# A change to a kernel

A Trainium2 kernel in raw Bass. Each change is traced through the code before it is run; then its result is given, and at the end why.

## The inputs

From the reference program:

~~~python
kernel_name = 'mk_sandwich_d2_jaxref_r8_a6b464'
~~~

The reference program's inputs, by name, type and shape:

~~~text
L0_attn_x: float32 [8, 256, 256]
L0_attn_Wq: float32 [256, 256]
L0_attn_Wk: float32 [256, 256]
L0_attn_Wv: float32 [256, 256]
L0_attn_Wo: float32 [256, 256]
L0_ffn_Wr: float32 [64, 256]
L0_ffn_router_bias: float32 [64]
L0_ffn_affinity: float32 [64, 4]
L0_ffn_te_W1: float32 [128, 256]
L0_ffn_te_b1: float32 [128]
L0_ffn_te_W2: float32 [4, 128]
L0_ffn_te_b2: float32 [4]
L0_ffn_Wg: float32 [64, 256, 64]
L0_ffn_Wu: float32 [64, 256, 64]
L0_ffn_Wd: float32 [64, 64, 256]
L0_ffn_Sg: float32 [2, 256, 256]
L0_ffn_Su: float32 [2, 256, 256]
L0_ffn_Sd: float32 [2, 256, 256]
L1_attn_Wq: float32 [128, 256]
L1_attn_Wk: float32 [128, 256]
L1_attn_Wv: float32 [256, 256]
L1_attn_Wog: float32 [256, 256]
L1_attn_Wig: float32 [8, 256]
L1_attn_big: float32 [8]
L1_attn_Wfg: float32 [8, 256]
L1_attn_bfg: float32 [8]
L1_attn_gamma: float32 [8, 32]
L1_attn_Wout: float32 [256, 256]
L1_ffn_w_gate: float32 [256, 1024]
L1_ffn_w_up: float32 [256, 1024]
L1_ffn_w_down: float32 [1024, 256]
~~~

## The kernel

This version passes the check below. Parts that the changes do not touch are left out, as marked.

~~~python
from contextlib import ExitStack
import numpy as np
import concourse.bass as bass
from concourse import mybir
ALU = mybir.AluOpType
ACT = mybir.ActivationFunctionType
AXX = mybir.AxisListType.X
F32 = mybir.dt.float32
BF16 = mybir.dt.bfloat16
U32 = mybir.dt.uint32
P = 128
NB, T, D = 8, 256, 256
NT = NB * T // P
KC = D // P
NG = NB * T // 512
H0, HD0 = 16, 16
H1, QK1, DV1 = 8, 16, 32
E, FE, TOPK, ND = 64, 64, 4, 4
NPAIR = E // 2
NSH = 4
NI = 8
CAP = 15.0
NEG = -3.0e38
LN_EPS, HEAD_EPS = 1e-5, 1e-6
class Chain:
    def __init__(self, eng, sem, base=0):
        self.eng, self.sem, self.base, self.n = eng, sem, base, 0
    def __call__(self, ins):
        self.n += 1
        ins.then_inc(self.sem, 1)
        self.eng.wait_ge(self.sem, self.base + self.n)
def build(nc, io, out):
    ctx = ExitStack()
    with ctx:
        def sb(name, shape, dt=F32):
            return ctx.enter_context(nc.sbuf_tensor(name, shape, dt))
        def sem(name):
            return ctx.enter_context(nc.semaphore(name))
        S = [ctx.enter_context(nc.psum_tensor(f"S{i}", [P, 512], F32)) for i in range(4)]
        T0 = ctx.enter_context(nc.psum_tensor("T0", [P, 512], F32))
        T1 = ctx.enter_context(nc.psum_tensor("T1", [P, 512], F32))
        Z = ctx.enter_context(nc.psum_tensor("Z", [P, 512], F32))
        O = ctx.enter_context(nc.psum_tensor("O", [P, 512], F32))
        TB = [T0, T1]
        x_sb = sb("x_sb", [P, NT, D])
        xall = sb("xall", [P, KC, NB * T])
        ident = sb("ident", [P, P])
        identb = sb("identb", [P, P], BF16)
        mask_ts = sb("mask_ts", [P, P], BF16)
# ... lines 50 to 57 left out
        def views(name, nbytes):
            arena = sb(name, [P, nbytes // 4])
            at = [0]
            def view(shape, dt=F32):
                n = int(np.prod(shape[1:]))
                words = n if dt in (F32, U32) else (n + 1) // 2
                v = arena[0:shape[0], at[0]:at[0] + words]
                at[0] += words
                assert at[0] * 4 <= nbytes, (name, at[0] * 4)
                if dt != F32:
                    v = v.bitcast(dt)
                if len(shape) == 3:
                    v = v.rearrange("p (a b) -> p a b", b=shape[2])
                if len(shape) == 4:
                    v = v.rearrange("p (a b c) -> p a b c", b=shape[2], c=shape[3])
                return v
            def rewind():
                at[0] = 0
            return view, rewind
        view, rewind = views("attn_w", 25 * 512)
        wq0 = view([P, KC, 512])
        wk0 = view([P, KC, 512])
        wv0 = view([P, KC, D])
        wo0 = view([P, KC, D])
        wr = view([P, KC, E])
# ... lines 83 to 95 left out
        view, rewind = views("ffn_w", (96 + 12) * 1024)
# ... lines 97 to 120 left out
        rbias = sb("rbias", [P, E])
        lg_all = sb("lg_all", [P, NT, E])
        xmT = sb("xmT", [P, KC, NB])
        view, rewind = views("work", 39 * 1024)
        xn = view([P, 2, D])
        xnT = view([P, KC, T])
        tmp = view([P, 2, D])
        qT = view([P, 4, T])
        kT = view([P, 4, T])
        vaug = view([P, 2, H0, HD0 + 1])
        prob = [view([P, 2, 384]) for _ in range(2)]
        probT = [view([P, 2, 384]) for _ in range(2)]
        negmax = view([P, 2, H0])
        rden = view([P, 2, 4])
        z_sb = view([P, 2, D])
        zT = view([P, KC, T])
        xn2 = view([P, 2, D])
        xn2T = view([P, KC, T])
# ... lines 139 to 151 left out
        for _ in range(3):
# ... lines 153 to 196 left out
        names = """x_in w_a w_te w_moe w_sh w_c w_d pool_c const_done vones
            ln_mv ln_rs
            a_xn a_xt a_xtc a_qk a_q a_k a_vps a_v a_sc a_mx a_exp a_pt a_ptc a_pv a_z a_zt a_ztc a_y
            a_xn2 a_x2t a_x2c a_xall a_xm a_lg a_lgc
            t_h1 t_h1c t_lg t_sub t_exp t_td t_tT t_tx t_dom r_sub r_exp r_comb r_cT r_split sel_done
            f_gu f_sg f_cb f_h f_y f_post
            c_xn c_xt c_xtc c_qk c_q c_k c_vog c_v c_eo c_gt c_tanh c_ls c_gates c_gT c_gcol c_em
            c_sd c_dec c_w c_pv c_hv c_hr c_ho c_hoT c_hoTc c_y c_xn4 c_x4t c_xall c_ones
            d_gu d_sg d_h d_abs d_hs d_y d_x o_out
            turn_v turn_p turn_t ch0 cha chr chb chc chd chp chpa chpb chpc chpd""".split()
        s = {n: sem(n) for n in names}
        block = ctx.enter_context(nc.Block())
        def hold(eng, name):
            eng.sem_inc(s[name], 1)
        def bc(ap, shape):
            return ap.to_broadcast(shape)
        @block.sync
        def _(sp):
            sp.dma_start(x_sb[:], io["x"].rearrange("(n p) d -> p n d", p=P)).then_inc(s["x_in"], 16)
            for dst, name in ((wq0, "wq0"), (wk0, "wk0"), (wv0, "wv0"), (wo0, "wo0"), (wr, "wr")):
                sp.dma_start(dst, io[name]).then_inc(s["w_a"], 16)
            for dst, name in ((te1[:], "te1"), (te_b1[:], "te_b1"), (te2[:], "te2"), (aff[:], "aff")):
                sp.dma_start(dst, io[name]).then_inc(s["w_te"], 16)
            sp.dma_start(te_b2[:], io["te_b2"].partition_broadcast(NB)).then_inc(s["w_te"], 16)
            sp.dma_start(rbias[:], io["rbias"].partition_broadcast(P)).then_inc(s["w_te"], 16)
            for dst, name in ((wg, "wg"), (wu, "wu"), (wd, "wd"), (sg_w, "sg"), (su_w, "su"), (sd_w, "sd")):
                sp.dma_start(dst, io[name]).then_inc(s["w_moe"], 16)
            sp.wait_ge(s["a_lg"], NB)
            for dst, name in ((wq1, "wq1"), (wk1, "wk1"), (wv1, "wv1"), (wog1, "wog1"), (wo1, "wo1"),
                              (wig, "wig"), (wfg, "wfg"), (big, "big"), (bfg, "bfg")):
                sp.dma_start(dst, io[name]).then_inc(s["w_c"], 16)
            sp.dma_start(gam, io["gam"].partition_broadcast(P)).then_inc(s["w_c"], 16)
            sp.wait_ge(s["f_y"], NG)
            for dst, name in ((gate, "gate"), (up, "up"), (down, "down")):
                sp.dma_start(dst, io[name]).then_inc(s["w_d"], 16)
            for g in range(NG):
                sp.wait_ge(s["d_x"], g + 2)
                sp.dma_start(out[g * 512:(g + 1) * 512, :].rearrange("(n p) d -> p n d", p=P),
                             x_sb[:, 4 * g:4 * g + 4, :]).then_inc(s["o_out"], 16)
            sp.wait_ge(s["o_out"], 16 * NG)
        @block.gpsimd
        def _(pool):
            ch = Chain(pool, s["pool_c"])
            pool.memset(ident[:], 0.0)
            pool.memset(identb[:], 0.0)
            pool.memset(mask_ts[:], 0.0)
            pool.memset(mask_st[:], 0.0)
            pool.memset(sel1[:], 0.0)
            pool.memset(mhalf[:], -0.5)
            pool.memset(vaug, 1.0)
            ch(pool.iota(iota[:], [[1, E]], base=0, channel_multiplier=0, allow_small_or_imprecise_dtypes=True))
            for m in (ident, identb):
                pool.affine_select(out=m[:], in_=m[:], compare_op=ALU.not_equal, fill=1.0, base=0,
                                   pattern=[[-1, P]], channel_multiplier=1)
            pool.affine_select(out=mask_ts[:], in_=mask_ts[:], compare_op=ALU.is_ge, fill=NEG, base=0,
                               pattern=[[-1, P]], channel_multiplier=1)
            pool.affine_select(out=mask_st[:], in_=mask_st[:], compare_op=ALU.is_ge, fill=NEG, base=0,
                               pattern=[[1, P]], channel_multiplier=-1)
            pool.affine_select(out=sel1[:], in_=sel1[:], compare_op=ALU.not_equal, fill=1.0, base=0,
                               pattern=[[-1, H1], [0, P]], channel_multiplier=1).then_inc(s["const_done"], 1)
            def ln_event(event, cp):
                pool.wait_ge(s["ln_mv"], event + 1)
                hold(pool, "turn_p")
                cp(pool.tensor_scalar(veps[:], mv[:, :, 1], LN_EPS, None, ALU.add))
                pool.tensor_tensor(rstd[:], veps[:], mhalf[:, 0:2], ALU.pow).then_inc(s["ln_rs"], 1)
            with pool.Fori(0, NB) as b:
                cp = Chain(pool, s["chpa"], b * 3)
                for k in range(3):
                    ln_event(b * 3 + k, cp)
            cs = Chain(pool, s["chp"])
            pool.wait_ge(s["a_lgc"], NB)
            cs(pool.memset(selE, 0.0))
            cs(pool.affine_select(out=selE[:, :, 0:64], in_=selE[:, :, 0:64], compare_op=ALU.not_equal, fill=1.0,
                                  base=0, pattern=[[-2, NPAIR], [0, 64]], channel_multiplier=1))
            pool.affine_select(out=selE[:, :, 64:128], in_=selE[:, :, 64:128], compare_op=ALU.not_equal, fill=1.0,
                               base=-1, pattern=[[-2, NPAIR], [0, 64]], channel_multiplier=1).then_inc(s["sel_done"], 1)
            with pool.Fori(0, NG) as g:
                cp = Chain(pool, s["chpb"], g * 2)
                for k in range(2):
                    ln_event(3 * NB + g * 2 + k, cp)
            pool.wait_ge(s["f_post"], NG + 1)
            pool.memset(v1, 1.0)
            pool.memset(ones1, 1.0).then_inc(s["c_ones"], 1)
            base = 3 * NB + 2 * NG
            with pool.Fori(0, NB) as b:
                cp = Chain(pool, s["chpc"], b * 4)
                ln_event(base + b * 3, cp)
                pool.wait_ge(s["c_hv"], b + 1)
                hold(pool, "turn_p")
                cp(pool.tensor_scalar(hv, hv, 1.0 / DV1, HEAD_EPS, ALU.mult, ALU.add))
                pool.tensor_tensor(hv, hv, mhalf[:], ALU.pow).then_inc(s["c_hr"], 1)
                ln_event(base + b * 3 + 1, cp)
                ln_event(base + b * 3 + 2, cp)
            with pool.Fori(0, NG) as g:
                cp = Chain(pool, s["chpd"], g * 2)
                for k in range(2):
                    ln_event(base + 3 * NB + g * 2 + k, cp)
        @block.scalar
        def _(act):
            with act.Fori(0, NB) as b:
                act.wait_ge(s["a_xt"], b + 1)
                act.activation(xnT, T0[:].rearrange("p (a b) -> p a b", b=T), ACT.Copy).then_inc(s["a_xtc"], 1)
                for g in range(4):
                    act.wait_ge(s["a_qk"], b * 4 + g + 1)
                    act.activation(qT[:, g, :], S[g][:, 0:T], ACT.Copy, scale=0.25).then_inc(s["a_q"], 1)
                for u in range(8):
                    act.wait_ge(s["a_mx"], b * 8 + u + 1)
                    if u >= 2:
                        act.wait_ge(s["a_pt"], b * 8 + u - 1)
                    for r in range(2):
                        h = 2 * u + r
                        bank = S[2 * (u % 2) + r]
                        act.activation(prob[u % 2][:, r, 0:128], bank[:, 0:128], ACT.Exp, bias=negmax[:, 0, h:h + 1])
                        last = act.activation(prob[u % 2][:, r, 128:384], bank[:, 128:384], ACT.Exp,
                                              bias=negmax[:, 1, h:h + 1])
                    last.then_inc(s["a_exp"], 1)
                act.wait_ge(s["a_zt"], b + 1)
                act.activation(zT, T0[:].rearrange("p (a b) -> p a b", b=T), ACT.Copy).then_inc(s["a_ztc"], 1)
                act.wait_ge(s["a_x2t"], b + 1)
                act.activation(xn2T, T0[:].rearrange("p (a b) -> p a b", b=T), ACT.Copy).then_inc(s["a_x2c"], 1)
                act.activation(xall[:, :, bass.ds(b * T, T)], T0[:].rearrange("p (a b) -> p a b", b=T),
                               ACT.Copy).then_inc(s["a_xall"], 1)
            act.wait_ge(s["t_h1"], 1)
            act.wait_ge(s["w_te"], 96)
            act.activation(h1T[:], S[0][:, 0:NB], ACT.Gelu, bias=te_b1[:, 0:1], scale=1.0 / T).then_inc(s["t_h1c"], 1)
            act.wait_ge(s["t_sub"], 1)
            act.activation(td[:], tl[:], ACT.Exp).then_inc(s["t_exp"], 1)
            act.wait_ge(s["r_sub"], 1)
            act.activation(comb, lg, ACT.Exp).then_inc(s["r_exp"], 1)
            with act.Fori(0, NG) as g:
                for j in range(NPAIR + NSH):
# ... lines 328 to 331 left out
            with act.Fori(0, NB) as b:
                act.wait_ge(s["c_xt"], b + 1)
                act.activation(xnT, T0[:].rearrange("p (a b) -> p a b", b=T), ACT.Copy).then_inc(s["c_xtc"], 1)
                act.wait_ge(s["c_gt"], b + 1)
                act.activation(gi, S[2][0:H1, 0:T], ACT.Tanh, bias=big15, scale=1.0 / CAP)
                act.activation(gf, S[2][0:H1, T:2 * T], ACT.Tanh, bias=bfg15, scale=1.0 / CAP).then_inc(s["c_tanh"], 1)
                for g in range(2):
                    act.wait_ge(s["c_qk"], b * 2 + g + 1)
                    act.activation(q1[:, g, :], S[g][:, 0:T], ACT.Copy, scale=0.25).then_inc(s["c_q"], 1)
                act.wait_ge(s["c_vog"], b + 1)
                act.activation(eo, Z[:].rearrange("p (a b) -> p a b", b=D), ACT.Exp, scale=-1.0).then_inc(s["c_eo"], 1)
                act.wait_ge(s["c_tanh"], b * 3 + 1)
                act.activation(gf, gf, ACT.Exp, scale=-CAP).then_inc(s["c_tanh"], 1)
                act.wait_ge(s["c_tanh"], b * 3 + 2)
                act.activation(gls, gf, ACT.Ln, bias=1.0).then_inc(s["c_ls"], 1)
                act.wait_ge(s["c_gcol"], b + 1)
                act.activation(em, S[3][:, 16:32].rearrange("p (a b) -> p a b", b=H1), ACT.Exp,
# ... lines 349 to 359 left out
                act.activation(xall[:, :, bass.ds(b * T, T)], T0[:].rearrange("p (a b) -> p a b", b=T),
                               ACT.Copy).then_inc(s["c_xall"], 1)
                act.nop().then_inc(s["c_tanh"], 1)
            with act.Fori(0, NG) as g:
# ... lines 364 to 375 left out
        def _(pe):
            def transposes(src, bank):
                for t in range(2):
                    for c in range(KC):
                        last = pe.transpose(bank[:, c * T + t * P:c * T + (t + 1) * P], src[:, t, c * P:(c + 1) * P],
                                            ident[:])
                return last
            def project(dst, lhs, rhs, t):
                for c in range(KC):
                    last = pe.matmul(dst, lhs[:, c, t * P:(t + 1) * P], rhs[:, c, :], start=(c == 0), stop=(c == KC - 1))
                return last
            pe.wait_ge(s["const_done"], 1)
            pe.wait_ge(s["w_a"], 80)
            for n in ("a_xall", "f_post", "c_xall", "d_x"):
                pe.sem_inc(s[n], 1)
            with pe.Fori(0, NB) as b:
                pe.wait_ge(s["a_xn"], b + 1)
                pe.wait_ge(s["a_xall"], b + 1)
                transposes(xn, T0).then_inc(s["a_xt"], 1)
                pe.wait_ge(s["a_xtc"], b + 1)
                for g in range(4):
                    for w, o in ((wq0, 0), (wk0, T)):
                        for c in range(KC):
                            last = pe.matmul(S[g][:, o:o + T], w[:, c, g * P:(g + 1) * P], xnT[:, c, :],
                                             start=(c == 0), stop=(c == KC - 1))
                    last.then_inc(s["a_qk"], 1)
                for t in range(2):
                    last = project(O[:, t * D:(t + 1) * D], xnT, wv0, t)
                last.then_inc(s["a_vps"], 1)
                pe.wait_ge(s["a_q"], b * 4 + 4)
                pe.wait_ge(s["a_k"], b * 4 + 4)
                def scores(u):
                    if u >= 2:
                        pe.wait_ge(s["a_exp"], b * 8 + u - 1)
                    for r in range(2):
                        h = 2 * u + r
                        g, p0 = h // 4, 32 * (h % 4)
                        bank = S[2 * (u % 2) + r]
                        q, k = qT[p0:p0 + HD0, g, :], kT[p0:p0 + HD0, g, :]
                        pe.matmul(bank[:, 0:128], q[:, 0:128], k[:, 0:128], start=True, stop=False)
                        pe.matmul(bank[:, 0:128], identb[:], mask_ts[:], start=False, stop=True)
                        pe.matmul(bank[:, 128:384], q[:, 128:256], k, start=True, stop=True)
                        last = pe.matmul(bank[:, 256:384], identb[:], mask_ts[:], start=False, stop=True,
                                         skip_group_check=True)
                    last.then_inc(s["a_sc"], 1)
                def prob_transposes(u):
                    pe.wait_ge(s["a_exp"], b * 8 + u + 1)
                    if u >= 1:
                        pe.wait_ge(s["a_ptc"], b * 8 + u)
                    for r in range(2):
                        for c in range(3):
                            last = pe.transpose(TB[r][:, c * P:(c + 1) * P], prob[u % 2][:, r, c * P:(c + 1) * P],
                                                ident[:])
                    last.then_inc(s["a_pt"], 1)
                def values(u):
                    pe.wait_ge(s["a_ptc"], b * 8 + u + 1)
                    g = u // 2
                    if u % 2 == 0 and g >= 2:
                        pe.wait_ge(s["a_z"], b * 4 + g - 1)
                    for r in range(2):
                        h = 2 * u + r
                        zb, o = (Z, O)[g % 2], (h % 4) * (HD0 + 1)
                        pt = probT[u % 2][:, r, :]
                        pe.matmul(zb[:, o:o + 17], pt[:, 0:128], vaug[:, 0, h, :], start=True, stop=True)
                        pe.matmul(zb[:, o + 68:o + 85], pt[:, 128:256], vaug[:, 0, h, :], start=True, stop=False)
                        last = pe.matmul(zb[:, o + 68:o + 85], pt[:, 256:384], vaug[:, 1, h, :], start=False, stop=True)
                    last.then_inc(s["a_pv"], 1)
                pe.wait_ge(s["a_v"], b + 1)
                for u in range(10):
                    if u < 8:
                        scores(u)
                    if u >= 2:
                        values(u - 2)
                    if 1 <= u <= 8:
                        prob_transposes(u - 1)
                pe.wait_ge(s["a_z"], b * 4 + 4)
                transposes(z_sb, T0).then_inc(s["a_zt"], 1)
                pe.wait_ge(s["a_ztc"], b + 1)
                for t in range(2):
                    last = project(O[:, t * D:(t + 1) * D], zT, wo0, t)
                last.then_inc(s["a_y"], 1)
                pe.wait_ge(s["a_xn2"], b + 1)
                transposes(xn2, T0).then_inc(s["a_x2t"], 1)
                pe.wait_ge(s["a_x2c"], b + 1)
                for t in range(2):
                    last = project(Z[:, t * E:(t + 1) * E], xn2T, wr, t)
                last.then_inc(s["a_lg"], 1)
            pe.wait_ge(s["a_xm"], NB)
            pe.wait_ge(s["w_te"], 96)
            for c in range(KC):
                last = pe.matmul(S[0][:, 0:NB], te1[:, c, :], xmT[:, c, :], start=(c == 0), stop=(c == KC - 1))
            last.then_inc(s["t_h1"], 1)
            pe.wait_ge(s["t_h1c"], 1)
            pe.matmul(S[1][0:NB, 0:ND], h1T[:], te2[:], start=True, stop=True).then_inc(s["t_lg"], 1)
            pe.wait_ge(s["t_td"], 1)
            pe.transpose(S[2][0:ND, 0:NB], td[:], ident[0:NB, 0:NB]).then_inc(s["t_tT"], 1)
            pe.wait_ge(s["t_tx"], 1)
            for i in range(NB):
# ... lines 474 to 481 left out
            pe.wait_ge(s["w_moe"], 96)
            pe.wait_ge(s["a_xall"], NB + 1)
            def group_down(h, w, first, final):
                for t in range(4):
                    bank, o = (Z, O)[t // 2], (t % 2) * D
# ... lines 487 to 489 left out
            NJ = NPAIR + NSH
# ... lines 491 to 597 left out
                def down2(q):
                    pe.wait_ge(s["d_hs"], g * 2 + q + 1)
                    for j in range(4):
                        last = group_down(hs[q][:, j, :], down[:, 4 * q + j, :], q == 0 and j == 0, q == 1 and j == 3)
                    return last
# ... lines 603 to 608 left out
        def _(dve):
            def ln_stats(srcs, event, ch):
                hold(dve, "turn_v")
                for t, src in enumerate(srcs):
                    last = dve.bn_stats(st[:, t, :], src)
                ch(last)
                hold(dve, "turn_v")
                for t in range(2):
                    last = dve.bn_aggr(mv[:, t, :], st[:, t, :])
                last.then_inc(s["ln_mv"], 1)
                dve.wait_ge(s["ln_rs"], event + 1)
            def ln_apply(dsts, srcs):
                for t, (dst, src) in enumerate(zip(dsts, srcs)):
                    last = dve.tensor_scalar(dst, src, mv[:, t, 0:1], rstd[:, t:t + 1], ALU.subtract, ALU.mult)
                return last
            def tile(i):
                return x_sb[:, bass.ds(i, 1), :].squeeze(1)
            dve.wait_ge(s["x_in"], 16)
            PER = 9
            with dve.Fori(0, NB) as b:
                ch = Chain(dve, s["cha"], b * PER)
                rows = [tile(2 * b + t) for t in range(2)]
                ln_stats(rows, b * 3, ch)
                ln_apply([xn[:, t, :] for t in range(2)], rows).then_inc(s["a_xn"], 1)
                for g in range(4):
                    dve.wait_ge(s["a_q"], b * 4 + g + 1)
                    dve.tensor_copy(kT[:, g, :], S[g][:, T:2 * T]).then_inc(s["a_k"], 1)
                dve.wait_ge(s["a_vps"], b + 1)
                dve.wait_ge(s["const_done"], 1)
                dve.tensor_copy(vaug[:, :, :, 0:HD0].rearrange("p t h e -> p (t h) e"),
                                O[:].rearrange("p (h e) -> p h e", e=HD0)).then_inc(s["a_v"], 1)
                def maxima(u):
                    dve.wait_ge(s["a_sc"], b * 8 + u + 1)
                    for r in range(2):
                        h = 2 * u + r
                        bank = S[2 * (u % 2) + r]
                        dve.tensor_reduce(negmax[:, 0, h:h + 1], bank[:, 0:128], AXX, ALU.max, negate=True)
                        last = dve.tensor_reduce(negmax[:, 1, h:h + 1], bank[:, 128:384], AXX, ALU.max, negate=True)
                    last.then_inc(s["a_mx"], 1)
                def copies(u):
                    dve.wait_ge(s["a_pt"], b * 8 + u + 1)
                    for r in range(2):
                        last = dve.tensor_copy(probT[u % 2][:, r, :], TB[r][:, 0:384])
                    last.then_inc(s["a_ptc"], 1)
                def normalise(g):
                    dve.wait_ge(s["a_pv"], b * 8 + 2 * g + 2)
                    zz = (Z, O)[g % 2][:, 0:136].rearrange("p (t h e) -> p t h e", t=2, e=HD0 + 1)
                    ch(dve.reciprocal(rden, zz[:, :, :, HD0]))
                    dve.tensor_tensor(z_sb[:, :, g * 64:(g + 1) * 64].rearrange("p t (h e) -> p t h e", e=HD0),
                                      zz[:, :, :, 0:HD0], bc(rden.unsqueeze(3), [P, 2, 4, HD0]),
                                      ALU.mult).then_inc(s["a_z"], 1)
                for u in range(10):
                    if u < 8:
                        maxima(u)
                    if u >= 4 and u % 2 == 0:
                        normalise(u // 2 - 2)
                    if 1 <= u <= 8:
                        copies(u - 1)
                normalise(3)
                dve.wait_ge(s["a_y"], b + 1)
                ys = [O[:, t * D:(t + 1) * D] for t in range(2)]
                ln_stats(ys, b * 3 + 1, ch)
                ch(ln_apply([tmp[:, t, :] for t in range(2)], ys))
                both = x_sb[:, bass.ds(2 * b, 2), :]
                ch(dve.tensor_tensor(both, both, tmp, ALU.add))
                ln_stats(rows, b * 3 + 2, ch)
                ln_apply([xn2[:, t, :] for t in range(2)], rows).then_inc(s["a_xn2"], 1)
                dve.wait_ge(s["a_x2c"], b + 1)
                dve.tensor_reduce(xmT[:, :, bass.ds(b, 1)], xn2T, AXX,
                                  ALU.add).then_inc(s["a_xm"], 1)
                dve.wait_ge(s["a_lg"], b + 1)
                dve.tensor_copy(lg_all[:, bass.ds(2 * b, 2), :],
                                Z[:, 0:2 * E].rearrange("p (t e) -> p t e", e=E)).then_inc(s["a_lgc"], 1)
                assert ch.n == PER, ch.n
            ch = Chain(dve, s["chr"])
            dve.wait_ge(s["w_te"], 96)
            dve.wait_ge(s["t_lg"], 1)
            ch(dve.tensor_tensor(tl[:], S[1][0:NB, 0:ND], te_b2[:], ALU.add))
            ch(dve.tensor_reduce(tm[:], tl[:], AXX, ALU.max, negate=True))
            dve.tensor_scalar(tl[:], tl[:], tm[:, 0:1], None, ALU.add).then_inc(s["t_sub"], 1)
            dve.wait_ge(s["t_exp"], 1)
            ch(dve.tensor_reduce(tm[:], td[:], AXX, ALU.add))
            ch(dve.reciprocal(tm[:], tm[:]))
            dve.tensor_scalar(td[:], td[:], tm[:, 0:1], None, ALU.mult).then_inc(s["t_td"], 1)
            dve.wait_ge(s["t_tT"], 1)
            dve.tensor_copy(tdx, bc(S[2][0:ND, 0:NB].unsqueeze(2), [ND, NB, P])).then_inc(s["t_tx"], 1)
            dve.wait_ge(s["t_dom"], 1)
            ch(dve.tensor_scalar(dom[:].rearrange("p b e -> p (b e)"), S[3][:], 0.5, None, ALU.mult))
            dve.wait_ge(s["a_lgc"], NB)
            ch(dve.tensor_tensor(lg.rearrange("p (b t) e -> p b t e", t=2),
                                 lg_all[:].rearrange("p (b t) e -> p b t e", t=2),
# ... lines 700 to 708 left out
            ch(dve.tensor_copy(topf[:], topi[:]))
            dve.tensor_tensor(lg, lg, bc(rmx[:].unsqueeze(2), [P, NT, E]), ALU.subtract).then_inc(s["r_sub"], 1)
            iob = bc(iota[:].unsqueeze(1), [P, NT, E])
            for k in range(TOPK):
# ... lines 713 to 732 left out
            last.then_inc(s["r_split"], 1)
            def group_residual(g, event, ch, done):
                for k, bank in enumerate((Z, O)):
                    ys = [bank[:, t * D:(t + 1) * D] for t in range(2)]
                    ln_stats(ys, event + k, ch)
                    ch(ln_apply([tmp4[:, 2 * k + t, :] for t in range(2)], ys))
                rows = x_sb[:, bass.ds(4 * g, 4), :]
                dve.tensor_tensor(rows, rows, tmp4, ALU.add).then_inc(done, 1)
            NJ = NPAIR + NSH
            PERB = NPAIR + 4
            with dve.Fori(0, NG) as g:
                ch = Chain(dve, s["chb"], g * PERB)
                for j in range(NJ):
                    dve.wait_ge(s["f_sg"], g * NJ + j + 1)
                    sg = sgl[j % 2]
                    if j < NPAIR:
                        dve.wait_ge(s["f_cb"], g * NPAIR + j + 1)
                        ch(dve.tensor_tensor(sg, sg, TB[j % 2][:], ALU.mult))
                    dve.tensor_tensor(hh[j % 2], sg, S[2 + j % 2][:], ALU.mult).then_inc(s["f_h"], 1)
                dve.wait_ge(s["f_y"], g + 1)
                group_residual(g, 3 * NB + 2 * g, ch, s["f_post"])
                assert ch.n == PERB, ch.n
            ch = Chain(dve, s["ch0"])
            dve.wait_ge(s["w_c"], 160)
            dve.wait_ge(s["c_ones"], 1)
            dve.tensor_scalar(big15, big, 1.0 / CAP, None, ALU.mult)
            ch(dve.tensor_scalar(bfg15, bfg, 1.0 / CAP, None, ALU.mult))
            base = 3 * NB + 2 * NG
            PERC = 21
            with dve.Fori(0, NB) as b:
                ch = Chain(dve, s["chc"], b * PERC)
                rows = [tile(2 * b + t) for t in range(2)]
                ln_stats(rows, base + b * 3, ch)
                ln_apply([xn[:, t, :] for t in range(2)], rows).then_inc(s["c_xn"], 1)
                for g in range(2):
                    dve.wait_ge(s["c_q"], b * 2 + g + 1)
# ... lines 769 to 824 left out
            PERD = 10
# ... lines 826 to 854 left out
    def kmajor(w):
        return np.ascontiguousarray(w.reshape(KC, P, -1).transpose(1, 0, 2))
    def heads(w, n, k):
        wt = np.zeros((D, n, 32), w.dtype)
        wt[:, :, :k] = w.T.reshape(D, n, k)
        return kmajor(wt.reshape(D, n * 32))
    def strips(w):
        return np.ascontiguousarray(w.reshape(-1, P, D).transpose(1, 0, 2))
# ... lines 863 to 884 left out
def kernel(**inputs):
# ... lines 886 to 889 left out
    for name, v in _laid_out({k: np.asarray(v) for k, v in inputs.items()}).items():
        arrays[f"in_{name}"] = np.ascontiguousarray(v)
        io[name] = nc.dram_tensor(f"in_{name}", v.shape, mybir.dt.from_np(v.dtype), kind="ExternalInput").ap()
    out = nc.dram_tensor("out", (NB * T, D), F32, kind="ExternalOutput").ap()
# ... lines 894 to 897 left out
~~~

## The check

Each version is built for the chip and then run in the instruction-level simulator with its race detector on. The run must end, and the outputs must be finite and agree with the reference within bounds. A version can fail by a data race, a semaphore race, a deadlock, NaN or inf, wrong values, a read of memory that it has not written, or a refusal by the build. The simulator fills memory that was never written with NaN and refuses most reads of bytes that still belong to an earlier tile.

## Change 1, to the kernel above

~~~diff
--- before.py
+++ after.py
@@ -121,18 +121,17 @@
         rbias = sb("rbias", [P, E])
         lg_all = sb("lg_all", [P, NT, E])
         xmT = sb("xmT", [P, KC, NB])
-        view, rewind = views("work", 39 * 1024)
+        view, rewind = views("work", 39 * 1024 + 768)
         xn = view([P, 2, D])
         xnT = view([P, KC, T])
         tmp = view([P, 2, D])
         qT = view([P, 4, T])
         kT = view([P, 4, T])
-        vaug = view([P, 2, H0, HD0 + 1])
-        prob = [view([P, 2, 384]) for _ in range(2)]
+        vpad = view([P, 2, H0, 2 * HD0])
+        prob = [view([P, 2, 384]) for _ in range(3)]
         probT = [view([P, 2, 384]) for _ in range(2)]
         negmax = view([P, 2, H0])
-        rden = view([P, 2, 4])
-        z_sb = view([P, 2, D])
+        rowsum = view([P, 2, H0])
         zT = view([P, KC, T])
         xn2 = view([P, 2, D])
         xn2T = view([P, KC, T])
@@ -197,17 +196,19 @@
         names = """x_in w_a w_te w_moe w_sh w_c w_d pool_c const_done vones
             ln_mv ln_rs
             a_xn a_xt a_xtc a_qk a_q a_k a_vps a_v a_sc a_mx a_exp a_pt a_ptc a_pv a_z a_zt a_ztc a_y
-            a_xn2 a_x2t a_x2c a_xall a_xm a_lg a_lgc
+            a_norm a_yr a_xn2 a_x2t a_x2c a_xall a_xm a_lg a_lgc
             t_h1 t_h1c t_lg t_sub t_exp t_td t_tT t_tx t_dom r_sub r_exp r_comb r_cT r_split sel_done
             f_gu f_sg f_cb f_h f_y f_post
             c_xn c_xt c_xtc c_qk c_q c_k c_vog c_v c_eo c_gt c_tanh c_ls c_gates c_gT c_gcol c_em
             c_sd c_dec c_w c_pv c_hv c_hr c_ho c_hoT c_hoTc c_y c_xn4 c_x4t c_xall c_ones
             d_gu d_sg d_h d_abs d_hs d_y d_x o_out
-            turn_v turn_p turn_t ch0 cha chr chb chc chd chp chpa chpb chpc chpd""".split()
+            turn_v turn_p turn_t ch0 chc0 cha chr chb chc chd chp chpa chpb chpc chpd""".split()
         s = {n: sem(n) for n in names}
         block = ctx.enter_context(nc.Block())
         def hold(eng, name):
             eng.sem_inc(s[name], 1)
+        def halves(bank):
+            return bank[:].rearrange("p (a b) -> p a b", b=T)
         def bc(ap, shape):
             return ap.to_broadcast(shape)
         @block.sync
@@ -243,7 +244,7 @@
             pool.memset(mask_st[:], 0.0)
             pool.memset(sel1[:], 0.0)
             pool.memset(mhalf[:], -0.5)
-            pool.memset(vaug, 1.0)
+            pool.memset(vpad, 0.0)
             ch(pool.iota(iota[:], [[1, E]], base=0, channel_multiplier=0, allow_small_or_imprecise_dtypes=True))
             for m in (ident, identb):
                 pool.affine_select(out=m[:], in_=m[:], compare_op=ALU.not_equal, fill=1.0, base=0,
@@ -259,10 +260,8 @@
                 hold(pool, "turn_p")
                 cp(pool.tensor_scalar(veps[:], mv[:, :, 1], LN_EPS, None, ALU.add))
                 pool.tensor_tensor(rstd[:], veps[:], mhalf[:, 0:2], ALU.pow).then_inc(s["ln_rs"], 1)
-            with pool.Fori(0, NB) as b:
-                cp = Chain(pool, s["chpa"], b * 3)
-                for k in range(3):
-                    ln_event(b * 3 + k, cp)
+            with pool.Fori(0, 3 * NB) as e:
+                ln_event(e, Chain(pool, s["chpa"], e))
             cs = Chain(pool, s["chp"])
             pool.wait_ge(s["a_lgc"], NB)
             cs(pool.memset(selE, 0.0))
@@ -293,29 +292,47 @@
                     ln_event(base + 3 * NB + g * 2 + k, cp)
         @block.scalar
         def _(act):
-            with act.Fori(0, NB) as b:
+            def input_copy(b):
                 act.wait_ge(s["a_xt"], b + 1)
-                act.activation(xnT, T0[:].rearrange("p (a b) -> p a b", b=T), ACT.Copy).then_inc(s["a_xtc"], 1)
-                for g in range(4):
+                act.activation(xnT, halves(O), ACT.Copy).then_inc(s["a_xtc"], 1)
+            def query_copies(b, groups):
+                for g in groups:
                     act.wait_ge(s["a_qk"], b * 4 + g + 1)
                     act.activation(qT[:, g, :], S[g][:, 0:T], ACT.Copy, scale=0.25).then_inc(s["a_q"], 1)
+            def exponentials(b, u):
+                act.wait_ge(s["a_mx"], b * 8 + u + 1)
+                if u >= 3:
+                    act.wait_ge(s["a_pt"], b * 8 + u - 2)
+                for r in range(2):
+                    h = 2 * u + r
+                    bank = S[2 * (u % 2) + r]
+                    act.activation(prob[u % 3][:, r, 0:128], bank[:, 0:128], ACT.Exp, bias=negmax[:, 0, h:h + 1],
+                                   accum_out=rowsum[:, 0, h:h + 1])
+                    last = act.activation(prob[u % 3][:, r, 128:384], bank[:, 128:384], ACT.Exp,
+                                          bias=negmax[:, 1, h:h + 1], accum_out=rowsum[:, 1, h:h + 1])
+                last.then_inc(s["a_exp"], 1)
+            def next_input_copies(b):
+                act.wait_ge(s["a_x2t"], b + 1)
+                act.activation(xn2T, halves(O), ACT.Copy).then_inc(s["a_x2c"], 1)
+                act.activation(xall[:, :, bass.ds(b * T, T)], halves(O), ACT.Copy).then_inc(s["a_xall"], 1)
+            def attention(b, first, last):
                 for u in range(8):
-                    act.wait_ge(s["a_mx"], b * 8 + u + 1)
-                    if u >= 2:
-                        act.wait_ge(s["a_pt"], b * 8 + u - 1)
-                    for r in range(2):
-                        h = 2 * u + r
-                        bank = S[2 * (u % 2) + r]
-                        act.activation(prob[u % 2][:, r, 0:128], bank[:, 0:128], ACT.Exp, bias=negmax[:, 0, h:h + 1])
-                        last = act.activation(prob[u % 2][:, r, 128:384], bank[:, 128:384], ACT.Exp,
-                                              bias=negmax[:, 1, h:h + 1])
-                    last.then_inc(s["a_exp"], 1)
-                act.wait_ge(s["a_zt"], b + 1)
-                act.activation(zT, T0[:].rearrange("p (a b) -> p a b", b=T), ACT.Copy).then_inc(s["a_ztc"], 1)
-                act.wait_ge(s["a_x2t"], b + 1)
-                act.activation(xn2T, T0[:].rearrange("p (a b) -> p a b", b=T), ACT.Copy).then_inc(s["a_x2c"], 1)
-                act.activation(xall[:, :, bass.ds(b * T, T)], T0[:].rearrange("p (a b) -> p a b", b=T),
-                               ACT.Copy).then_inc(s["a_xall"], 1)
+                    exponentials(b, u)
+                    if u == 2 and not first:
+                        next_input_copies(b - 1)
+                    if u == 6 and not last:
+                        input_copy(b + 1)
+                if not last:
+                    query_copies(b + 1, range(4))
+                act.wait_ge(s["a_pv"], b * 8 + 8)
+                act.activation(zT, halves(Z), ACT.Copy).then_inc(s["a_ztc"], 1)
+            input_copy(0)
+            query_copies(0, range(4))
+            attention(0, True, False)
+            with act.Fori(1, NB - 1) as b:
+                attention(b, False, False)
+            attention(NB - 1, False, True)
+            next_input_copies(NB - 1)
             act.wait_ge(s["t_h1"], 1)
             act.wait_ge(s["w_te"], 96)
             act.activation(h1T[:], S[0][:, 0:NB], ACT.Gelu, bias=te_b1[:, 0:1], scale=1.0 / T).then_inc(s["t_h1c"], 1)
@@ -388,78 +405,108 @@
             pe.wait_ge(s["w_a"], 80)
             for n in ("a_xall", "f_post", "c_xall", "d_x"):
                 pe.sem_inc(s[n], 1)
-            with pe.Fori(0, NB) as b:
+            def input_transposes(b):
                 pe.wait_ge(s["a_xn"], b + 1)
-                pe.wait_ge(s["a_xall"], b + 1)
-                transposes(xn, T0).then_inc(s["a_xt"], 1)
-                pe.wait_ge(s["a_xtc"], b + 1)
-                for g in range(4):
-                    for w, o in ((wq0, 0), (wk0, T)):
-                        for c in range(KC):
-                            last = pe.matmul(S[g][:, o:o + T], w[:, c, g * P:(g + 1) * P], xnT[:, c, :],
-                                             start=(c == 0), stop=(c == KC - 1))
-                    last.then_inc(s["a_qk"], 1)
+                transposes(xn, O).then_inc(s["a_xt"], 1)
+            def project_qk(b, g):
+                if g == 0:
+                    pe.wait_ge(s["a_xtc"], b + 1)
+                for w, o in ((wq0, 0), (wk0, T)):
+                    for c in range(KC):
+                        last = pe.matmul(S[g][:, o:o + T], w[:, c, g * P:(g + 1) * P], xnT[:, c, :],
+                                         start=(c == 0), stop=(c == KC - 1))
+                last.then_inc(s["a_qk"], 1)
+            def project_v(b):
                 for t in range(2):
                     last = project(O[:, t * D:(t + 1) * D], xnT, wv0, t)
                 last.then_inc(s["a_vps"], 1)
+            def scores(b, u):
+                if u >= 2:
+                    pe.wait_ge(s["a_exp"], b * 8 + u - 1)
+                for r in range(2):
+                    h = 2 * u + r
+                    g, p0 = h // 4, 32 * (h % 4)
+                    bank = S[2 * (u % 2) + r]
+                    q, k = qT[p0:p0 + HD0, g, :], kT[p0:p0 + HD0, g, :]
+                    pe.matmul(bank[:, 0:128], q[:, 0:128], k[:, 0:128], start=True, stop=False)
+                    pe.matmul(bank[:, 0:128], identb[:], mask_ts[:], start=False, stop=True)
+                    pe.matmul(bank[:, 128:384], q[:, 128:256], k, start=True, stop=True)
+                    last = pe.matmul(bank[:, 256:384], identb[:], mask_ts[:], start=False, stop=True,
+                                     skip_group_check=True)
+                last.then_inc(s["a_sc"], 1)
+            def prob_transposes(b, u, first):
+                pe.wait_ge(s["a_norm"], b * 8 + u + 1)
+                if u >= 1:
+                    pe.wait_ge(s["a_ptc"], b * 8 + u)
+                elif not first:
+                    pe.wait_ge(s["a_yr"], b)
+                for r in range(2):
+                    for c in range(3):
+                        last = pe.transpose(TB[r][:, c * P:(c + 1) * P], prob[u % 3][:, r, c * P:(c + 1) * P],
+                                            ident[:])
+                last.then_inc(s["a_pt"], 1)
+            def values(b, u):
+                pe.wait_ge(s["a_ptc"], b * 8 + u + 1)
+                p0, o = 32 * (u % 4), (u // 4) * T
+                for r in range(2):
+                    h, pt = 2 * u + r, probT[u % 2][:, r, :]
+                    pe.matmul(Z[p0:p0 + 32, o:o + T], vpad[:, 0, h, :], pt[:, 0:256], start=(r == 0), stop=True,
+                              skip_group_check=True)
+                    last = pe.matmul(Z[p0:p0 + 32, o + 128:o + T], vpad[:, 1, h, :], pt[:, 256:384], start=False,
+                                     stop=True, skip_group_check=True)
+                last.then_inc(s["a_pv"], 1)
+            def next_input_transposes(b):
+                pe.wait_ge(s["a_xn2"], b + 1)
+                transposes(xn2, O).then_inc(s["a_x2t"], 1)
+            def router_logits(b):
+                pe.wait_ge(s["a_xall"], b + 2)
+                for t in range(2):
+                    last = project(O[:, t * E:(t + 1) * E], xn2T, wr, t)
+                last.then_inc(s["a_lg"], 1)
+            def attention(b, first, last):
                 pe.wait_ge(s["a_q"], b * 4 + 4)
                 pe.wait_ge(s["a_k"], b * 4 + 4)
-                def scores(u):
-                    if u >= 2:
-                        pe.wait_ge(s["a_exp"], b * 8 + u - 1)
-                    for r in range(2):
-                        h = 2 * u + r
-                        g, p0 = h // 4, 32 * (h % 4)
-                        bank = S[2 * (u % 2) + r]
-                        q, k = qT[p0:p0 + HD0, g, :], kT[p0:p0 + HD0, g, :]
-                        pe.matmul(bank[:, 0:128], q[:, 0:128], k[:, 0:128], start=True, stop=False)
-                        pe.matmul(bank[:, 0:128], identb[:], mask_ts[:], start=False, stop=True)
-                        pe.matmul(bank[:, 128:384], q[:, 128:256], k, start=True, stop=True)
-                        last = pe.matmul(bank[:, 256:384], identb[:], mask_ts[:], start=False, stop=True,
-                                         skip_group_check=True)
-                    last.then_inc(s["a_sc"], 1)
-                def prob_transposes(u):
-                    pe.wait_ge(s["a_exp"], b * 8 + u + 1)
-                    if u >= 1:
-                        pe.wait_ge(s["a_ptc"], b * 8 + u)
-                    for r in range(2):
-                        for c in range(3):
-                            last = pe.transpose(TB[r][:, c * P:(c + 1) * P], prob[u % 2][:, r, c * P:(c + 1) * P],
-                                                ident[:])
-                    last.then_inc(s["a_pt"], 1)
-                def values(u):
-                    pe.wait_ge(s["a_ptc"], b * 8 + u + 1)
-                    g = u // 2
-                    if u % 2 == 0 and g >= 2:
-                        pe.wait_ge(s["a_z"], b * 4 + g - 1)
-                    for r in range(2):
-                        h = 2 * u + r
-                        zb, o = (Z, O)[g % 2], (h % 4) * (HD0 + 1)
-                        pt = probT[u % 2][:, r, :]
-                        pe.matmul(zb[:, o:o + 17], pt[:, 0:128], vaug[:, 0, h, :], start=True, stop=True)
-                        pe.matmul(zb[:, o + 68:o + 85], pt[:, 128:256], vaug[:, 0, h, :], start=True, stop=False)
-                        last = pe.matmul(zb[:, o + 68:o + 85], pt[:, 256:384], vaug[:, 1, h, :], start=False, stop=True)
-                    last.then_inc(s["a_pv"], 1)
-                pe.wait_ge(s["a_v"], b + 1)
-                for u in range(10):
+                for u in range(11):
                     if u < 8:
-                        scores(u)
-                    if u >= 2:
-                        values(u - 2)
-                    if 1 <= u <= 8:
-                        prob_transposes(u - 1)
-                pe.wait_ge(s["a_z"], b * 4 + 4)
-                transposes(z_sb, T0).then_inc(s["a_zt"], 1)
+                        scores(b, u)
+                    if u == 0:
+                        pe.wait_ge(s["a_v"], b + 1)
+                    if 2 <= u <= 9:
+                        prob_transposes(b, u - 2, first)
+                    if u == 3 and not first:
+                        next_input_transposes(b - 1)
+                    if u == 4 and not first:
+                        router_logits(b - 1)
+                    if u == 6 and not last:
+                        if not first:
+                            pe.wait_ge(s["a_lgc"], b)
+                        input_transposes(b + 1)
+                    if u >= 3:
+                        values(b, u - 3)
+                    if u == 8 and not last:
+                        pe.wait_ge(s["a_exp"], b * 8 + 7)
+                        project_qk(b + 1, 0)
+                        project_qk(b + 1, 1)
+                    if u == 9 and not last:
+                        pe.wait_ge(s["a_exp"], b * 8 + 8)
+                        project_qk(b + 1, 2)
+                        project_qk(b + 1, 3)
+                if not last:
+                    project_v(b + 1)
                 pe.wait_ge(s["a_ztc"], b + 1)
                 for t in range(2):
-                    last = project(O[:, t * D:(t + 1) * D], zT, wo0, t)
-                last.then_inc(s["a_y"], 1)
-                pe.wait_ge(s["a_xn2"], b + 1)
-                transposes(xn2, T0).then_inc(s["a_x2t"], 1)
-                pe.wait_ge(s["a_x2c"], b + 1)
-                for t in range(2):
-                    last = project(Z[:, t * E:(t + 1) * E], xn2T, wr, t)
-                last.then_inc(s["a_lg"], 1)
+                    last_mm = project(T1[:, t * D:(t + 1) * D], zT, wo0, t)
+                last_mm.then_inc(s["a_y"], 1)
+            input_transposes(0)
+            for g in range(4):
+                project_qk(0, g)
+            project_v(0)
+            attention(0, True, False)
+            with pe.Fori(1, NB - 1) as b:
+                attention(b, False, False)
+            attention(NB - 1, False, True)
+            next_input_transposes(NB - 1)
+            router_logits(NB - 1)
             pe.wait_ge(s["a_xm"], NB)
             pe.wait_ge(s["w_te"], 96)
             for c in range(KC):
@@ -624,62 +671,97 @@
             def tile(i):
                 return x_sb[:, bass.ds(i, 1), :].squeeze(1)
             dve.wait_ge(s["x_in"], 16)
-            PER = 9
-            with dve.Fori(0, NB) as b:
-                ch = Chain(dve, s["cha"], b * PER)
+            def input_norm(b, ch):
                 rows = [tile(2 * b + t) for t in range(2)]
-                ln_stats(rows, b * 3, ch)
+                ln_stats(rows, event(b), ch)
                 ln_apply([xn[:, t, :] for t in range(2)], rows).then_inc(s["a_xn"], 1)
+            def key_copies(b):
                 for g in range(4):
                     dve.wait_ge(s["a_q"], b * 4 + g + 1)
                     dve.tensor_copy(kT[:, g, :], S[g][:, T:2 * T]).then_inc(s["a_k"], 1)
+            def value_copy(b):
                 dve.wait_ge(s["a_vps"], b + 1)
-                dve.wait_ge(s["const_done"], 1)
-                dve.tensor_copy(vaug[:, :, :, 0:HD0].rearrange("p t h e -> p (t h) e"),
-                                O[:].rearrange("p (h e) -> p h e", e=HD0)).then_inc(s["a_v"], 1)
-                def maxima(u):
-                    dve.wait_ge(s["a_sc"], b * 8 + u + 1)
-                    for r in range(2):
-                        h = 2 * u + r
-                        bank = S[2 * (u % 2) + r]
-                        dve.tensor_reduce(negmax[:, 0, h:h + 1], bank[:, 0:128], AXX, ALU.max, negate=True)
-                        last = dve.tensor_reduce(negmax[:, 1, h:h + 1], bank[:, 128:384], AXX, ALU.max, negate=True)
-                    last.then_inc(s["a_mx"], 1)
-                def copies(u):
-                    dve.wait_ge(s["a_pt"], b * 8 + u + 1)
-                    for r in range(2):
-                        last = dve.tensor_copy(probT[u % 2][:, r, :], TB[r][:, 0:384])
-                    last.then_inc(s["a_ptc"], 1)
-                def normalise(g):
-                    dve.wait_ge(s["a_pv"], b * 8 + 2 * g + 2)
-                    zz = (Z, O)[g % 2][:, 0:136].rearrange("p (t h e) -> p t h e", t=2, e=HD0 + 1)
-                    ch(dve.reciprocal(rden, zz[:, :, :, HD0]))
-                    dve.tensor_tensor(z_sb[:, :, g * 64:(g + 1) * 64].rearrange("p t (h e) -> p t h e", e=HD0),
-                                      zz[:, :, :, 0:HD0], bc(rden.unsqueeze(3), [P, 2, 4, HD0]),
-                                      ALU.mult).then_inc(s["a_z"], 1)
-                for u in range(10):
-                    if u < 8:
-                        maxima(u)
-                    if u >= 4 and u % 2 == 0:
-                        normalise(u // 2 - 2)
-                    if 1 <= u <= 8:
-                        copies(u - 1)
-                normalise(3)
+                for r in range(2):
+                    last = dve.tensor_copy(
+                        vpad[:, :, r::2, r * HD0:(r + 1) * HD0].rearrange("p t h e -> p (t h) e"),
+                        O[:].rearrange("p (t h r e) -> p (t h) r e", t=2, r=2, e=HD0)[:, :, r, :])
+                last.then_inc(s["a_v"], 1)
+            def maxima(b, u):
+                dve.wait_ge(s["a_sc"], b * 8 + u + 1)
+                for r in range(2):
+                    h = 2 * u + r
+                    bank = S[2 * (u % 2) + r]
+                    dve.tensor_reduce(negmax[:, 0, h:h + 1], bank[:, 0:128], AXX, ALU.max, negate=True)
+                    last = dve.tensor_reduce(negmax[:, 1, h:h + 1], bank[:, 128:384], AXX, ALU.max, negate=True)
+                last.then_inc(s["a_mx"], 1)
+            def normalise(b, u, ch):
+                dve.wait_ge(s["a_exp"], b * 8 + u + 1)
+                sums = rowsum[:, :, 2 * u:2 * u + 2]
+                ch(dve.reciprocal(sums, sums))
+                for r in range(2):
+                    h, pr = 2 * u + r, prob[u % 3][:, r, :]
+                    dve.tensor_scalar(pr[:, 0:128], pr[:, 0:128], rowsum[:, 0, h:h + 1], None, ALU.mult)
+                    last = dve.tensor_scalar(pr[:, 128:384], pr[:, 128:384], rowsum[:, 1, h:h + 1], None, ALU.mult)
+                last.then_inc(s["a_norm"], 1)
+            def copies(b, u):
+                dve.wait_ge(s["a_pt"], b * 8 + u + 1)
+                for r in range(2):
+                    last = dve.tensor_copy(probT[u % 2][:, r, :], TB[r][:, 0:384])
+                last.then_inc(s["a_ptc"], 1)
+            def residual(b, ch):
+                rows = [tile(2 * b + t) for t in range(2)]
                 dve.wait_ge(s["a_y"], b + 1)
-                ys = [O[:, t * D:(t + 1) * D] for t in range(2)]
-                ln_stats(ys, b * 3 + 1, ch)
+                ys = [T1[:, t * D:(t + 1) * D] for t in range(2)]
+                ln_stats(ys, post_event(b), ch)
                 ch(ln_apply([tmp[:, t, :] for t in range(2)], ys))
                 both = x_sb[:, bass.ds(2 * b, 2), :]
+                dve.sem_inc(s["a_yr"], 1)
                 ch(dve.tensor_tensor(both, both, tmp, ALU.add))
-                ln_stats(rows, b * 3 + 2, ch)
+                ln_stats(rows, post_event(b) + 1, ch)
                 ln_apply([xn2[:, t, :] for t in range(2)], rows).then_inc(s["a_xn2"], 1)
+            def router_copies(b):
                 dve.wait_ge(s["a_x2c"], b + 1)
-                dve.tensor_reduce(xmT[:, :, bass.ds(b, 1)], xn2T, AXX,
-                                  ALU.add).then_inc(s["a_xm"], 1)
+                dve.tensor_reduce(xmT[:, :, bass.ds(b, 1)], xn2T, AXX, ALU.add).then_inc(s["a_xm"], 1)
                 dve.wait_ge(s["a_lg"], b + 1)
                 dve.tensor_copy(lg_all[:, bass.ds(2 * b, 2), :],
-                                Z[:, 0:2 * E].rearrange("p (t e) -> p t e", e=E)).then_inc(s["a_lgc"], 1)
-                assert ch.n == PER, ch.n
+                                O[:, 0:2 * E].rearrange("p (t e) -> p t e", e=E)).then_inc(s["a_lgc"], 1)
+            def event(b):
+                return b if isinstance(b, int) and b == 0 else 3 * b - 2
+            def post_event(b):
+                return 3 * b + 2
+            def attention(b, first, last):
+                ch = Chain(dve, s["cha"], A_LINKS(b))
+                for u in range(11):
+                    if u < 8:
+                        maxima(b, u)
+                    if u == 1 and not first:
+                        residual(b - 1, ch)
+                    if 1 <= u <= 8:
+                        normalise(b, u - 1, ch)
+                    if u == 5 and not first:
+                        router_copies(b - 1)
+                    if u == 5 and not last:
+                        input_norm(b + 1, ch)
+                    if 2 <= u <= 9:
+                        copies(b, u - 2)
+                if not last:
+                    key_copies(b + 1)
+                    value_copy(b + 1)
+                return ch.n
+            ch = Chain(dve, s["ch0"])
+            input_norm(0, ch)
+            key_copies(0)
+            dve.wait_ge(s["const_done"], 1)
+            value_copy(0)
+            def A_LINKS(b):
+                return 0 if isinstance(b, int) and b == 0 else 9 + (b - 1) * 13
+            assert attention(0, True, False) == 9
+            with dve.Fori(1, NB - 1) as b:
+                assert attention(b, False, False) == 13
+            n = attention(NB - 1, False, True)
+            ch = Chain(dve, s["cha"], A_LINKS(NB - 1) + n)
+            residual(NB - 1, ch)
+            router_copies(NB - 1)
             ch = Chain(dve, s["chr"])
             dve.wait_ge(s["w_te"], 96)
             dve.wait_ge(s["t_lg"], 1)
@@ -752,7 +834,7 @@
                 dve.wait_ge(s["f_y"], g + 1)
                 group_residual(g, 3 * NB + 2 * g, ch, s["f_post"])
                 assert ch.n == PERB, ch.n
-            ch = Chain(dve, s["ch0"])
+            ch = Chain(dve, s["chc0"])
             dve.wait_ge(s["w_c"], 160)
             dve.wait_ge(s["c_ones"], 1)
             dve.tensor_scalar(big15, big, 1.0 / CAP, None, ALU.mult)
~~~

### Trace

1. The hunks in order.
 - Work arena: 39936 to 40704 bytes. `vaug` becomes `vpad` [P,2,16,32], `prob` has three slots, `rden`/`z_sb` go, `rowsum` comes.
 - Semaphores: `a_norm`, `a_yr`, `chc0` added; helper `halves`.
 - Pool: `vpad` zeroed; the layer-norm loop becomes 24 single trips of `ln_event(e, ...)`.
 - ACT: software-pipelined batches, `accum_out=rowsum`, copies read O and Z instead of T0.
 - PE: batches peeled as 0, 1..6, 7; input transposes, V and router logits in O, z transposed in Z, y in T1.
 - DVE: same peeling, `normalise` on `prob`, `residual(b - 1)` deferred into batch b, new event numbers.
 - The later constant chain moves from `ch0` to `chc0`.

2. Space. Words: xn, xnT, tmp 1536; qT, kT 2048; vpad 1024; prob 2304; probT 1536; negmax and rowsum 64; zT, xn2, xn2T 1536. The sum is 10048 words, 40192 bytes, under 40704. Lines 139 to 151 are left out; the arena only grew.

3. Is the new value product right? Head h = 2u+r sits in `vpad` columns 16r..16r+15, zeros elsewhere from `pool.memset(vpad, 0.0)`, which precedes `const_done` and the DVE wait before `value_copy(0)`. Output row is 32*(u%4)+16r+e, half u//4, so the feature is 16h+e, which is what `wo0` expects in `zT`. `pt[:, 0:256]` holds keys 0..127 against all queries; `pt[:, 256:384]` holds keys 128..255 against queries 128..255, landing at `o + 128`. Layout holds.

4. Does `start=(r == 0)` spoil an open group in Z? The Trainium skill's PSUM page says the bits are cleared per bank and 32-partition quadrant, data untouched. u=0 and u=4 share quadrant 0; u=0 is finished by then. Within a u, the first matmul sets bits on all 256 columns, and the other three add. Nothing is lost.

5. Slots of `prob`. u=3 reuses slot 0 after `a_pt >= 8b+1`, the transposes of u=0. Across batches, u=0,1,2 use slots last held by 6, 7, 5 of the previous batch; ACT has passed `a_pv >= b * 8 + 8` there, which follows all transposes. `normalise` writes in place after `a_exp`, and PE reads after `a_norm`. `probT[u%2]` is rewritten after `a_pt` of u, issued behind `values(u-2)` on PE, whose matmuls complete in program order by the skill's TensorE page. Closed.

6. Bank O in batch 1: V is read by `value_copy`, and `a_v >= 2` is awaited at u=0; xn2 transposes at u=3; ACT's two copies end with `a_xall` = 2; `router_logits(0)` waits for 0+2 = 2, right with PE's initial increment; DVE copies, and `a_lgc >= 1` guards `input_transposes(2)` at u=6; `a_xtc >= 3` guards `project_v(2)`. T1: y(0) is read by `residual(0)`, and `a_yr >= 1` guards `prob_transposes(1, 0)`. The increment follows a chained wait on `ln_apply`. S banks: next q/k projections wait `a_exp` 8b+7 and 8b+8. Each edge has a wait.

7. Chain counts. Batch 0: 8 reciprocals + 1 input norm = 9. Middle: 8 + 4 from `residual` + 1 = 13. Bases 9+(b-1)*13, with batch 7 starting at 87 and adding 12; the tail starts at 99. Both asserts hold. `chc0` starts from zero.

8. Mid-batch progress, u=5 and 6, b=1. DVE at u=5 needs `a_sc` of 5 and `a_lg`, given by PE at u=4; then `input_norm(2)` raises `a_xn` to 3; PE at u=6 waits for 3. ACT after exp(6) waits for the transposes of PE u=6. No cycle here.

9. Event numbers must equal the running count of `ln_stats` calls, since the call raises `ln_mv` by one and then runs `dve.wait_ge(s["ln_rs"], event + 1)`. By hand:
 - `input_norm(0)`: 0, wait 1.
 - batch 0, u=5, `input_norm(1)`: 3*1-2 = 1.
 - batch 1: `residual(0)` 2, 3; `input_norm(2)` 4.
 - batch 2: `residual(1)` 5, 6; `input_norm(3)` 7.
 - batch 6: `residual(5)` 17, 18; `input_norm(7)` 19.
 - batch 7: `residual(6)` 20, 21; then `if u == 5 and not last` is false, so no input norm takes number 22.

10. Does the tail fit? Before `residual(NB - 1, ch)` there were 8 + 14 = 22 calls, numbers 0 to 21. The next call is number 22, but `post_event(7)` returns 3*7+2 = 23. DVE raises `ln_mv` from 22 to 23 and waits for `ln_rs >= 24`.

11. Can anything supply the 24th? Pool trip e=22 waits `ln_mv >= 23`, is met, and raises `ln_rs` to 23. Trip e=23 waits `ln_mv >= 24`. That needs the second `ln_stats` of the same residual, which lies behind DVE's blocked wait. Printed increments of `ln_rs` are only in Pool's `ln_event`; of `ln_mv`, only in DVE's `ln_stats`. Pool cannot leave its loop (24 trips), and DVE cannot move. A cycle of two, on every schedule.

12. Who else stops: PE waits `a_xn2 >= 8` in `next_input_transposes(7)`, ACT waits `a_x2t >= 8`, and SP waits `a_lg >= 8`. All depend on DVE.

13. Remaining operands. `value_copy` merges t and h (steps 512 and 64, 8*64 = 512), a legal access. Z output starts at 0/32/64/96, the tile positions the skill allows. `accum_out` into SBUF is an ACT output the skill describes. None of these fails earlier on the printed lines.

14. Weighing: data ordering, space and chain counts close; the tail event number does not, and it is certain. The forecast is a hang after batch 7's attention, DVE waiting for `ln_rs` 24 and Pool for `ln_mv` 24, both counters at 23.

Verdict before the run: it deadlocks (chance of passing: 3 in 100).

### Result

The version deadlocked.

~~~text
DeadlockException: Deadlock detected!
simulate(): machine quiescent with 33 timeline(s) still parked — deadlock:
  core 0 I-128: parked on SemWait { wait: SyncWait { sync_type: semaphore, id: 110, ant_name: Some("ln_mv"), wait_mode: sem_ge_reg, wait_value: None, wait_reg: Some("Pool_tmp_125") }, receive_overhead_ns: 8 }
  core 0 I-1514: parked on SemWait { wait: SyncWait { sync_type: semaphore, id: 132, ant_name: Some("a_xn2"), wait_mode: sem_ge_imm, wait_value: Some(8), wait_reg: None }, receive_overhead_ns: 29 }
  core 0 I-3029: parked on SemWait { wait: SyncWait { sync_type: semaphore, id: 111, ant_name: Some("ln_rs"), wait_mode: sem_ge_imm, wait_value: Some(24), wait_reg: None }, receive_overhead_ns: 7 }
[cut]
~~~

## Trying a fix

Steps 9 to 12 found this fault. The parked `ln_rs` wait for 24 is DVE's in `residual(NB - 1, ch)`; the register wait on `ln_mv` is Pool's, and `a_xn2` at 8 is PE's. The message is cut after these. `post_event` must give 22 for the final batch.

~~~diff
--- before.py
+++ after.py
@@ -729,5 +729,5 @@
                 return b if isinstance(b, int) and b == 0 else 3 * b - 2
             def post_event(b):
-                return 3 * b + 2
+                return 3 * b + (1 if isinstance(b, int) and b == NB - 1 else 2)
             def attention(b, first, last):
                 ch = Chain(dve, s["cha"], A_LINKS(b))
~~~

The last residual now uses events 22 and 23, so its waits are for 23 and 24, which Pool's 24 trips supply. The layer-norm after it begins at `3 * NB`, which is 24. Other batches keep their numbers, and no chain count or space changes. The remaining risk is a race or wrong value in the tail or the later phases, which the hang hid; the printed waits around O, T1 and `xn2T` appear to close. Chance of passing: 86 in 100.

The patched version passed the check.

The run confirms that with 22 and 23 for the last batch the counts close, the program ends and the outputs agree; the patched version was not run on a chip. The patch cures the fault: the threshold 24 that could not be reached becomes 23, the count that Pool's answer to that call gives, and no wait is added. It gives up no overlap and no part of the change. The printed lines show no other place to mend.

## Why change 1 failed

An event number passed to `ln_stats` must equal the number of earlier calls, because Pool's trip e answers call e. The rule comes from the code. Before the change each batch made three calls, numbered `b * 3` to `b * 3 + 2` in program order, and no batch skipped one. A chip would wait for ever too (not run); the Trainium skill's page on debugging hangs lists unsatisfiable waits as a cause.

The trace in hindsight. The forecast was right. Step 10 decided it, step 11 closed the cycle, and step 12's wait of PE is in the message too. The recounts hold: 10048 words, chain bases 87 and 99, events 0 to 21. The patched version, which changes `post_event` alone, passed, so the check found no other fault in the change.

To carry over. When a loop is software-pipelined and calls to a counted handshake get event numbers by formula, count the calls through the first, a middle and the last batch and the epilogue, since a call that one batch skips or adds shifts every later number.
